# A change to a kernel

A Trainium2 kernel in Tile for eight cores. Each change is traced through the code before it is run; then its result is given, and at the end why.

## The inputs

From the reference program:

~~~python
kernel_name = 'mk_seq_preln_d1_jaxref_r8_60cff7'
_drawn_inputs = setup_float32
def setup_float32(seed: int=0):
    np.random.seed(seed)
    _w = jnp.asarray
    def _L0_attn_setup():
        import jax, jax.numpy as jnp
        import numpy as np
        D_MODEL, D_STATE, BATCH, SEQ_LEN = (128, 64, 4, 512)
        key = jax.random.key(0)
        k1, k2, k3, k4 = jax.random.split(key, 4)
        x = jax.random.normal(k1, (BATCH, SEQ_LEN, D_MODEL), dtype=jnp.float32)
        A = jax.random.normal(k2, (D_STATE, D_STATE), dtype=jnp.float32) * 0.01
        B = jax.random.normal(k3, (D_STATE, D_MODEL), dtype=jnp.float32) * 0.01
        C = jax.random.normal(k4, (D_MODEL, D_STATE), dtype=jnp.float32) * 0.01
        D = jnp.ones((D_MODEL,), dtype=jnp.float32)
        return {'x': x, 'A': A, 'B': B, 'C': C, 'D': D}
    _L0_attn_in = _L0_attn_setup()
    def _L0_ffn_setup():
        import jax, jax.numpy as jnp
        import numpy as np
        B, S, H, F, E = (1, 256, 128, 256, 8)
        def _swiglu(x, wg, wu, wd):
            return jax.nn.silu(x @ wg.T) * (x @ wu.T) @ wd.T
        key = jax.random.key(0)
        ks = jax.random.split(key, 8)
        sc = 1.0 / np.sqrt(H)
        scf = 1.0 / np.sqrt(F)
        return {'hidden_states': jax.random.normal(ks[0], (B, S, H), jnp.float32), 'gate_w': jax.random.normal(ks[1], (E, H), jnp.float32) * sc, 'shared_gate': jax.random.normal(ks[2], (F, H), jnp.float32) * sc, 'shared_up': jax.random.normal(ks[3], (F, H), jnp.float32) * sc, 'shared_down': jax.random.normal(ks[4], (H, F), jnp.float32) * scf, 'r_gate': jax.random.normal(ks[5], (E, F, H), jnp.float32) * sc, 'r_up': jax.random.normal(ks[6], (E, F, H), jnp.float32) * sc, 'r_down': jax.random.normal(ks[7], (E, H, F), jnp.float32) * scf}
    _L0_ffn_in = _L0_ffn_setup()
    _d = {'L0_attn_x': _L0_attn_in['x'], 'L0_attn_A': _L0_attn_in['A'], 'L0_attn_B': _L0_attn_in['B'], 'L0_attn_C': _L0_attn_in['C'], 'L0_attn_D': _L0_attn_in['D'], 'L0_ffn_gate_w': _L0_ffn_in['gate_w'], 'L0_ffn_shared_gate': _L0_ffn_in['shared_gate'], 'L0_ffn_shared_up': _L0_ffn_in['shared_up'], 'L0_ffn_shared_down': _L0_ffn_in['shared_down'], 'L0_ffn_r_gate': _L0_ffn_in['r_gate'], 'L0_ffn_r_up': _L0_ffn_in['r_up'], 'L0_ffn_r_down': _L0_ffn_in['r_down']}
    _x0 = _d['L0_attn_x']
    _d['L0_attn_x'] = jax.random.normal(jax.random.fold_in(jax.random.key(0), 1), (16, 512, 128), dtype=_x0.dtype)
    del _x0
    return _d
def setup_float32(seed=0):
    import zlib
    import numpy as np
    out = dict(_drawn_inputs(seed))
    spreads = {'L0_attn_D': (1.0, 0.2)}
    factors = {'L0_attn_A': 35.827, 'L0_attn_B': 4.788, 'L0_attn_C': 4.686}
    for name, (base, spread) in spreads.items():
        noise = np.random.default_rng([zlib.crc32(name.encode()), seed]).standard_normal(out[name].shape)
        drawn = base * np.exp(spread * noise) if base else spread * noise
        out[name] = jnp.asarray(drawn.astype(out[name].dtype))
    for name, factor in factors.items():
        out[name] = (out[name] * factor).astype(out[name].dtype)
    return out
def setup_inputs():
    return {k: jnp.asarray(v).astype(jnp.bfloat16) for k, v in setup_float32(0).items()}
~~~

## The kernel

This version passes the check below.

~~~python
from concourse import bass, mybir
from concourse.libnrt import (
    PhysicalAddress,
    get_dma_mask_from_physical,
    logical_to_physical_core_id,
)
BF = mybir.dt.bfloat16
F16 = mybir.dt.float16
F32 = mybir.dt.float32
I32 = mybir.dt.int32
AF = mybir.ActivationFunctionType
OP = mybir.AluOpType
AX = mybir.AxisListType
ET = mybir.EngineType
NE = 8
CAP = 64
CORES = 8
SHIFT = 319
BIG = 2048
def input_shard_spec():
    eight = ("core_a", "core_b", "hbm")
    four = ("core_b", "hbm")
    return {"L0_attn_x": (eight, None, None)} | {
        n: (four, None, None) for n in ("L0_ffn_r_gate", "L0_ffn_r_up", "L0_ffn_r_down")}
def phys_of(lg, node):
    return logical_to_physical_core_id(lg % 128, node, trn_type="TRN2")
def die_of(arm):
    rank = arm.logical % CORES
    base = arm.logical - rank
    first = rank - rank % 4
    return rank, base, first, [phys_of(base + first + i, arm.node_id_4) for i in range(4)]
def sent_by(arm):
    return sum(bin(get_dma_mask_from_physical(arm.pa.phys, to)).count("1") for to in die_of(arm)[3])
def kernel(tc, ins, outs):
    nc = tc.nc
    V, S, G, T, Y = nc.vector, nc.scalar, nc.gpsimd, nc.tensor, nc.sync
    x_in = ins["L0_attn_x"]
    out = outs[0]
    todo = []
    def at(t, fn, *a):
        todo.append((t, len(todo), fn, a))
    with (
        tc.sbuf_pool(name="sb", bufs=1) as sb,
        tc.tile_pool(name="psc", bufs=2, space=bass.MemoryType.PSUM) as psc,
        tc.tile_pool(name="psf", bufs=4, space=bass.MemoryType.PSUM) as psf,
        tc.tile_pool(name="psx", bufs=1, space=bass.MemoryType.PSUM) as psx,
        tc.sbuf_pool(name="rot", bufs=3) as rot,
    ):
        def st(name, shape, dt=BF):
            return sb.tile(shape, dt, name=name, tag=name)
        cnt = [0]
        def ps(pool, dt=F32):
            cnt[0] += 1
            t = pool.tile([128, 512], F32, name=f"ps{cnt[0]}", tag="t")
            return t[:] if dt == F32 else t[:].bitcast(dt)
        x_sb = st("x_sb", [128, 2, 2, 2, 128])
        for k, q in ((0, Y), (1, S)):
            q.dma_start(
                out=x_sb[:, k].rearrange("p s j d -> p s (j d)"),
                in_=x_in[:, k * 256:(k + 1) * 256, :].rearrange("s (p j) d -> p s (j d)", j=2),
            )
        own = st("own", [128, 2, 3, 256])
        for i, nm in enumerate(("L0_ffn_r_gate", "L0_ffn_r_up")):
            Y.dma_start(out=own[:, :, i], in_=ins[nm][:, :, :].rearrange("e (p j) h -> p e (j h)", j=2))
        Y.dma_start(out=own[:, :, 2], in_=ins["L0_ffn_r_down"][:, :, :].rearrange("e h f -> h e f"))
        Bn = st("Bn", [64, 128])
        Y.dma_start(out=Bn[:], in_=ins["L0_attn_B"][:, :])
        A = ins["L0_attn_A"]
        acol = st("acol", [128, 1])
        Y.dma_start(out=acol[:], in_=bass.AP(getattr(A, "tensor", A), 0, [[0, 2], [65, 64], [1, 1]]))
        C = ins["L0_attn_C"]
        Cn = st("Cn", [128, 128])
        Y.dma_start(out=Cn[:].rearrange("p (i c) -> p i c", i=2), in_=bass.AP(getattr(C, "tensor", C), 0, [[64, 128], [0, 2], [1, 64]]))
        Dcol = st("Dcol", [128, 1])
        Y.dma_start(out=Dcol[:], in_=ins["L0_attn_D"][:].rearrange("(p o) -> p o", o=1))
        gwn = st("gwn", [8, 128])
        Y.dma_start(out=gwn[:], in_=ins["L0_ffn_gate_w"][:, :])
        shr = st("shr", [128, 3, 256])
        for i, nm in enumerate(("L0_ffn_shared_gate", "L0_ffn_shared_up")):
            Y.dma_start(out=shr[:, i], in_=ins[nm][:, :].rearrange("(p j) h -> p (j h)", j=2))
        Y.dma_start(out=shr[:, 2], in_=ins["L0_ffn_shared_down"][:, :])
        epst = st("epst", [128, 1], F32)
        G.memset(epst[:], 1e-5)
        mhalf = st("mhalf", [128, 4], F32)
        G.memset(mhalf[:], -0.5)
        ones = st("ones", [128, 128])
        G.memset(ones[:], 1.0)
        onesh = st("onesh", [128, 128], F16)
        G.memset(onesh[:], 1.0)
        warm = st("warm", [128, 1], F32)
        S.activation(warm[:], epst[:], AF.Sqrt, bias=epst[:], scale=1.0)
        identb = st("identb", [128, 128], BF)
        G.affine_select(identb[:], ones[:], [[-1, 128]], OP.is_equal, 0.0, base=0, channel_multiplier=1)
        identh = st("identh", [128, 128], F16)
        G.affine_select(identh[:], onesh[:], [[-1, 128]], OP.is_equal, 0.0, base=0, channel_multiplier=1)
        us = st("us", [128, 128])
        G.affine_select(us[:], ones[:], [[1, 128]], OP.is_gt, 0.0, base=0, channel_multiplier=-1)
        w1 = st("w1", [128, 128])
        G.affine_select(w1[:], us[:], [[-1, 128]], OP.not_equal, -float(BIG), base=0, channel_multiplier=1)
        npi = st("npi", [128, 1], I32)
        G.iota(npi[:], [[0, 1]], base=SHIFT, channel_multiplier=-1)
        npm = st("npm", [128, 1], F32)
        eoff = st("eoff", [128, 4, 8])
        iota = st("iota", [128, 8, CAP], F16)
        ei = st("ei", [128, 4, 8], I32)
        ioi = st("ioi", [128, 8, CAP], I32)
        def consts_late():
            G.iota(ei[:], [[0, 4], [256, 8]], base=0, channel_multiplier=0)
            G.tensor_copy(eoff[:], ei[:])
            G.iota(ioi[:], [[256, 8], [1, CAP]], base=-BIG, channel_multiplier=0)
            G.tensor_copy(iota[:], ioi[:])
            G.tensor_copy(npm[:], npi[:])
            G.tensor_scalar(npm[64:128], npm[64:128], float(CAP - 256), None, OP.add)
        class LN:
            def __init__(self, nm, src, dst):
                self.src, self.dst = src, dst
                self.stt = st(nm + "st", [128, 4, 6], F32)
                self.mv = st(nm + "mv", [128, 4, 2], F32)
                self.std = st(nm + "std", [128, 4], F32)
                self.rstd = st(nm + "rstd", [128, 4], F32)
                self.nb = st(nm + "nb", [128, 4], F32)
            def stats(self, *js):
                for j in js:
                    V.bn_stats(self.stt[:, j], self.src(j))
            def aggr(self):
                for j in range(4):
                    V.bn_aggr(self.mv[:, j], self.stt[:, j])
            def sqrt(self):
                S.activation(self.std[:], self.mv[:, :, 1], AF.Sqrt, bias=epst[:], scale=1.0)
            def recip(self, nb=True):
                V.reciprocal(self.rstd[:], self.std[:])
                if nb:
                    V.scalar_tensor_tensor(self.nb[:], self.mv[:, :, 0], -1.0, self.rstd[:], OP.mult, OP.mult)
            def rsqrt_pool(self):
                G.tensor_scalar(self.std[:], self.mv[:, :, 1], 1e-5, None, OP.add)
                G.tensor_tensor(self.rstd[:], self.std[:], mhalf[:], OP.pow)
            def nbias_pool(self):
                G.tensor_tensor(self.nb[:], self.mv[:, :, 0], self.rstd[:], OP.mult)
                G.tensor_scalar(self.nb[:], self.nb[:], -1.0, None, OP.mult)
            def nbias(self):
                V.scalar_tensor_tensor(self.nb[:], self.mv[:, :, 0], -1.0, self.rstd[:], OP.mult, OP.mult)
            def apply(self, j, e):
                if e is S:
                    S.activation(self.dst(j), self.src(j), AF.Identity, bias=self.nb[:, j:j + 1], scale=self.rstd[:, j:j + 1])
                else:
                    e.tensor_scalar(self.dst(j), self.src(j), self.mv[:, j, 0:1], self.rstd[:, j:j + 1], OP.subtract, OP.mult)
        xn = st("xn", [128, 2, 4, 128])
        xnT = st("xnT", [128, 2, 2, 256])
        hT = st("hT", [128, 512])
        smallT = st("smallT", [128, 200])
        diagD = st("diagD", [128, 128])
        BT, CT, gwT = smallT[:, 0:64], smallT[:, 64:192], smallT[:, 192:200]
        X1 = [psx.tile([128, 512], F32, name=f"X1{s}", tag=f"X1{s}") for s in range(2)]
        x2n = st("x2n", [128, 2, 4, 128])
        x2nT = st("x2nT", [128, 2, 512])
        mine = [st(f"mine{i}", [128, 768]) for i in range(2)]
        Wsh = st("Wsh", [128, 768])
        Wall = [st(f"Wall{i}", [128, 4, 768]) for i in range(2)]
        def wgu(e, i, b):
            o = i * 256 + b * 128
            return Wsh[:, o:o + 128] if e == 8 else Wall[e % 2][:, e // 2, o:o + 128]
        def wdn(e, b):
            o = 512 + b * 128
            return Wsh[:, o:o + 128] if e == 8 else Wall[e % 2][:, e // 2, o:o + 128]
        Dc32 = st("Dc32", [128, 1], F32)
        def x1blk(k, m):
            c = (k * 2 + m % 2) * 128
            return X1[m // 2][:, c:c + 128]
        def small_b():
            tp = ps(psf, BF)
            T.transpose(tp[:, 0:64], Bn[:], identb[0:64, 0:64])
            S.copy(BT, tp[:, 0:64])
        def small_d():
            V.tensor_copy(Dc32[:], Dcol[:])
            V.tensor_scalar(diagD[:], identb[:], Dc32[:, 0:1], None, OP.mult)
        def small_c():
            tp = ps(psf, BF)
            T.transpose(tp[:, 0:128], Cn[:], identb[:])
            T.transpose(tp[:, 128:136], gwn[:], identb[0:8, 0:8])
            S.copy(smallT[:, 64:200], tp[:, 0:136])
        def x1_init(s):
            T.matmul(X1[s][:], identb[:], x_sb[:, :, s].rearrange("p k j d -> p k (j d)"), start=True, stop=False,
                     skip_group_check=True)
        def xn_T(k):
            tp = ps(psc, BF)
            for m in range(4):
                T.transpose(tp[:, m * 128:(m + 1) * 128], xn[:, k, m], identb[:])
            S.copy(xnT[:, k].rearrange("d s (p j) -> d s j p", j=2), tp[:, 0:512].rearrange("d (s j p) -> d s j p", s=2, j=2))
        bus = {}
        def bu(k):
            b = bus[k] = ps(psf if k else psc)
            for s in range(2):
                T.matmul(b[64 * s:64 * s + 64, 0:256], BT, xnT[:, k, s], start=True, stop=True)
        def scan(k, lo=0, hi=256):
            c = k * 256 + lo
            V.tensor_tensor_scan(hT[:, c:k * 256 + hi], acol[:, 0:1].to_broadcast([128, hi - lo]), bus[k][:, lo:hi],
                                 0.0 if c == 0 else hT[:, c - 1:c], OP.mult, OP.add)
        def dmm(k):
            for m in range(4):
                T.matmul(x1blk(k, m), xnT[:, k, m // 2].rearrange("d (p j) -> d j p", j=2)[:, m % 2], diagD[:],
                         start=False, stop=False, skip_group_check=True)
        def cmm(k):
            for j in range(2):
                for s in range(2):
                    hv = hT[64 * s:64 * s + 64, k * 256:(k + 1) * 256].rearrange("c (p j) -> c j p", j=2)
                    T.matmul(x1blk(k, 2 * s + j), hv[:, j], CT[64 * s:64 * s + 64], start=False, stop=False,
                             skip_group_check=True)
        x2tp = {}
        def x2_T(k, s):
            tp = x2tp[k, s] = ps(psc, BF)
            for j in range(2):
                T.transpose(tp[:, j * 128:(j + 1) * 128], x2n[:, k, 2 * s + j], identb[:])
        def x2_ev(k, s, e=S):
            (S.copy if e is S else V.tensor_copy)(x2nT[:, k, s * 256:(s + 1) * 256], x2tp[k, s][:, 0:256])
        class R:
            pass
        def logits(k, r, s):
            if s == 0:
                r.lgp = ps(psc)
            for m in (2 * s, 2 * s + 1):
                T.matmul(r.lgp[:, m * 8:(m + 1) * 8], x2nT[:, k, m * 128:(m + 1) * 128], gwT, start=True, stop=True)
        def top(k, r):
            lg = r.lgp[:, 0:32].rearrange("p (m e) -> p m e", m=4)
            r.mx = st(f"mx{k}", [128, 4], F32)
            V.tensor_reduce(r.mx[:], lg, AX.X, OP.max)
            r.oh = st(f"oh{k}", [128, 4, 8])
            V.tensor_tensor(r.oh[:], lg, r.mx[:].unsqueeze(2).to_broadcast([128, 4, 8]), OP.is_equal)
        def score(k, r):
            r.th = st(f"th{k}", [128, 4], F32)
            S.activation(r.th[:], r.mx[:], AF.Tanh, scale=0.5)
        def cums(k, r):
            r.cum = ps(psc)[:, 0:32].rearrange("p (m e) -> p m e", m=4)
            T.matmul(r.cum, identb[:], eoff[:], start=True, stop=False, skip_group_check=True)
            T.matmul(r.cum, w1[:], r.oh[:], start=False, stop=False, skip_group_check=True)
            T.matmul(r.cum.rearrange("p (s j) e -> p j s e", j=2)[:, 1], ones[:],
                     r.oh[:].rearrange("p (s j) e -> p j s e", j=2)[:, 0], start=False, stop=True, skip_group_check=True)
        def slots(k, r):
            r.slot = st(f"slot{k}", [128, 4], F32)
            V.tensor_reduce(r.slot[:], r.cum, AX.X, OP.min)
            r.slh = st(f"slh{k}", [128, 4], F16)
            V.tensor_reduce(r.slh[:], r.cum, AX.X, OP.min)
            r.sc = st(f"sc{k}", [128, 4], F32)
            V.tensor_scalar(r.sc[:], r.th[:], 0.5, 0.5, OP.mult, OP.add)
            r.P = st(f"P{k}", [128, 4, 8 * CAP])
            r.srow = st(f"srow{k}", [128, 512], F16)
            r.PT = [st(f"PT{k}{s}", [128, 4, 256]) for s in range(2)]
        def srows(k, r):
            srp = ps(psc)
            for m in range(4):
                T.matmul(srp[:, m * 128:(m + 1) * 128], r.slh[:, m:m + 1].to_broadcast([128, 128]), identh[:], start=True,
                         stop=True)
            S.activation(r.srow[:], srp, AF.Identity, bias=npm[:], scale=1.0)
        def mkP(k, r, s):
            for m in (2 * s, 2 * s + 1):
                V.tensor_scalar(r.P[:, m], iota[:].rearrange("p e r -> p (e r)"), r.slot[:, m:m + 1], r.sc[:, m:m + 1],
                                OP.is_equal, OP.mult)
        def mkPT(k, r, s):
            for c in range(4):
                V.tensor_scalar(r.PT[s][:, c], r.srow[:, s * 256:(s + 1) * 256], float(512 * c - BIG + SHIFT), None, OP.is_equal)
        def w_gu(src, dst):
            tp = ps(psf, BF)
            for i in range(2):
                for j in range(2):
                    o = i * 256 + j * 128
                    T.transpose(tp[:, o:o + 128], src[:, i, j * 128:(j + 1) * 128], identb[:])
            S.copy(dst[:, 0:512], tp[:, 0:512])
        def w_dn(src, dst):
            tp = ps(psf, BF)
            for j in range(2):
                T.transpose(tp[:, j * 128:(j + 1) * 128], src[:, 2].rearrange("d (q j) -> d j q", j=2)[:, j], identb[:])
            S.copy(dst[:, 512:768], tp[:, 0:256])
        def share(i):
            for arm in tc.SwitchCoreId([ET.Pool], n=512):
                rank, base, first, peers = die_of(arm)
                for to in peers:
                    pa = PhysicalAddress.from_phys(to)
                    cc.remote_dma(Wall[i][:, rank - first], mine[i][:], remote_sem=cc.sems[4 + i], pid=pa.pnc,
                                  routing_id=pa.rid, dma_engine_mask=get_dma_mask_from_physical(arm.pa.phys, to),
                                  local_sem=cc.sems[6])
                cc.wait_inc(cc.sems[4 + i], sent_by(arm), acquire=[Wall[i][:]])
        recv = [st(f"recv{q}", [128, 8, 256]) for q in range(4)]
        class F:
            pass
        def gather(f):
            f.gp = ps(psf)
            for j in range(2):
                m = f.s * 2 + j
                T.matmul(f.gp, x2n[:, f.k, m], f.r.P[:, m], start=(j == 0), stop=(j == 1))
        def gather_ev(f):
            f.xs = rot.tile([128, 8 * CAP], BF, name=f"xs{f.q}", tag="xs", bufs=2)
            S.copy(f.xs[:], f.gp)
        def sh_mm(f):
            f.sp = [ps(psf), ps(psf)]
            for i in range(2):
                for b in range(2):
                    T.matmul(f.sp[i][:, b * 256:(b + 1) * 256], wgu(8, i, b),
                             x2nT[:, f.k, f.s * 256:(f.s + 1) * 256], start=True, stop=True)
        def sh_silu(f):
            f.sg = rot.tile([128, 512], BF, name=f"sg{f.q}", tag="sg", bufs=2)
            S.activation(f.sg[:], f.sp[0], AF.Silu)
        def sh_mul(f):
            f.sa = rot.tile([128, 512], BF, name=f"sa{f.q}", tag="sa", bufs=2)
            V.tensor_tensor(f.sa[:], f.sg[:], f.sp[1], OP.mult)
        def sh_dn(f):
            for j in range(2):
                for b in range(2):
                    T.matmul(x1blk(f.k, f.s * 2 + j), f.sa[:, b * 256 + j * 128:b * 256 + (j + 1) * 128], wdn(8, b),
                             start=False, stop=False, skip_group_check=True)
        def gu_mm(f, c):
            f.gu[c] = ps(psf)
            for i in range(2):
                for e2 in range(2):
                    e = 2 * c + e2
                    for b in range(2):
                        o = ((i * 2 + e2) * 2 + b) * CAP
                        T.matmul(f.gu[c][:, o:o + CAP], wgu(e, i, b), f.xs[:, e * CAP:(e + 1) * CAP],
                                 start=True, stop=True)
        def silu_table():
            S.activation(warm[:], epst[:], AF.Silu)
        def gu_silu(f, c):
            f.rg[c] = rot.tile([128, 256], BF, name=f"rg{f.q}{c}", tag="rg", bufs=4)
            S.activation(f.rg[c][:], f.gu[c][:, 0:256], AF.Silu)
        def gu_mul(f, c):
            f.ra[c] = rot.tile([128, 256], BF, name=f"ra{f.q}{c}", tag="ra", bufs=4)
            V.tensor_tensor(f.ra[c][:], f.rg[c][:], f.gu[c][:, 256:512], OP.mult)
        def dn_mm(f, c):
            if c == 0:
                f.yp = ps(psc)
            for b in range(2):
                for e2 in range(2):
                    o = (e2 * 2 + b) * CAP
                    T.matmul(f.yp[64 * e2:64 * e2 + 64, c * 128:(c + 1) * 128], f.ra[c][:, o:o + CAP], wdn(2 * c + e2, b),
                             start=(b == 0), stop=(b == 1), skip_group_check=True)
        def y_ev(f):
            f.y = rot.tile([128, 512], BF, name=f"y{f.q}", tag="y", bufs=2)
            S.copy(f.y[:], f.yp)
        def ungather(f):
            for c in range(4):
                for j in range(2):
                    T.matmul(x1blk(f.k, f.s * 2 + j), f.r.PT[f.s][:, c, j * 128:(j + 1) * 128], f.y[:, c * 128:(c + 1) * 128],
                             start=False, stop=(c == 3), skip_group_check=True)
        def fin(f):
            S.copy(recv[f.q][:, 0], X1[f.s][:, f.k * 256:(f.k + 1) * 256])
        l1 = [LN(f"l1{k}", lambda m, k=k: x_sb[:, k, m // 2, m % 2], lambda m, k=k: xn[:, k, m]) for k in range(2)]
        l2 = [LN(f"l2{k}", lambda m, k=k: x1blk(k, m), lambda m, k=k: x2n[:, k, m]) for k in range(2)]
        r = [R(), R()]
        consts_late()
        at(2.4, l1[0].stats, 0, 1, 2, 3)
        at(2.9, x1_init, 0)
        at(3.2, l1[0].aggr)
        at(3.3, l1[0].sqrt)
        at(3.4, w_gu, own[:, 0], mine[0])
        at(3.45, w_dn, own[:, 0], mine[0])
        at(3.51, l1[1].stats, 0, 1)
        at(3.9, l1[0].recip, False)
        at(4.0, l1[0].apply, 3, G)
        for m in range(3):
            at(4.1 + m * .22, l1[0].apply, m, V)
        at(4.15, small_b)
        at(4.8, l1[1].stats, 2, 3)
        at(5.0, xn_T, 0)
        at(5.02, x1_init, 1)
        at(5.05, share, 0)
        at(5.2, l1[1].aggr)
        at(5.5, l1[1].sqrt)
        at(5.6, bu, 0)
        at(5.62, small_c)
        at(5.65, small_d)
        at(5.7, l1[1].recip, False)
        at(5.95, scan, 0)
        at(6.3, dmm, 0)
        at(6.35, l1[1].apply, 2, G)
        at(6.36, l1[1].nbias)
        at(6.4, l1[1].apply, 1, S)
        at(6.41, l1[1].apply, 3, S)
        at(6.5, l1[1].apply, 0, V)
        at(6.75, cmm, 0)
        at(8.2, share, 1)
        at(7.0, l2[0].stats, 0, 1, 2, 3)
        at(7.05, xn_T, 1)
        at(8.15, w_gu, own[:, 1], mine[1])
        at(8.16, w_dn, own[:, 1], mine[1])
        at(7.6, bu, 1)
        at(7.8, l2[0].aggr)
        at(8.1, l2[0].sqrt)
        at(8.7, l2[0].recip)
        for j in (0, 1):
            at(8.8 + j * .3, l2[0].apply, j, V)
            at(8.8 + j * .3, l2[0].apply, 2 + j, S)
        at(9.11, x2_T, 0, 0)
        at(9.41, x2_T, 0, 1)
        at(9.15, scan, 1)
        at(9.2, x2_ev, 0, 0, V)
        at(9.5, x2_ev, 0, 1, V)
        at(9.45, silu_table)
        at(9.61, logits, 0, r[0], 0)
        at(9.62, logits, 0, r[0], 1)
        at(9.63, dmm, 1)
        at(9.75, top, 0, r[0])
        at(9.9, score, 0, r[0])
        at(10.0, cums, 0, r[0])
        at(10.05, cmm, 1)
        at(10.1, w_gu, shr, Wsh)
        at(10.15, w_dn, shr, Wsh)
        at(10.2, slots, 0, r[0])
        at(10.5, mkP, 0, r[0], 0)
        at(10.6, l2[1].stats, 0, 1, 2, 3)
        at(10.7, l2[1].aggr)
        at(10.75, l2[1].rsqrt_pool)
        at(11.9, mkP, 0, r[0], 1)
        at(10.76, l2[1].nbias_pool)
        for j in (0, 1):
            at(14.21 + j * .02, l2[1].apply, j, V)
            at(13.7 + j * .02, l2[1].apply, 2 + j, S)
        at(13.8, srows, 0, r[0])
        at(14.5, x2_T, 1, 0)
        at(14.8, x2_T, 1, 1)
        at(14.7, x2_ev, 1, 0)
        at(14.9, x2_ev, 1, 1)
        at(15.01, logits, 1, r[1], 0)
        at(15.02, logits, 1, r[1], 1)
        at(15.05, top, 1, r[1])
        at(15.06, score, 1, r[1])
        at(15.35, cums, 1, r[1])
        at(15.36, slots, 1, r[1])
        at(18.7, srows, 1, r[1])
        D = 3.5
        for q in range(4):
            f = F()
            f.q, f.k, f.s = q, q // 2, q % 2
            f.r = r[f.k]
            f.gu, f.rg, f.ra = {}, {}, {}
            b = 12.2 + q * D
            if q > 1:
                at(b - D + 1.3, mkP, f.k, f.r, f.s)
            at(b + 3.3, mkPT, f.k, f.r, f.s)
            at(b, gather, f)
            at(b + .1, gather_ev, f)
            at(b + .3, sh_mm, f)
            at(b + .5, sh_silu, f)
            at(b + 1.4, sh_mul, f)
            for c in range(4):
                at(b + 1.1 + .3 * c, gu_mm, f, c)
                at(b + 1.4 + .3 * c, gu_silu, f, c)
                at(b + 1.7 + .35 * c, gu_mul, f, c)
                at(b + D + .05 + .02 * c, dn_mm, f, c)
            at(b + 2.4, sh_dn, f)
            at(b + D + .3, y_ev, f)
            at(b + D + 1.3, ungather, f)
            at(b + D + 1.9, fin, f)
        with tc.collective(replica_groups=[list(range(8))], shared_outs=[r[:] for r in recv] + [w[:] for w in Wall], sems=7) as cc:
            with tc.manual_schedule(engines={ET.PE, ET.DVE, ET.Activation, ET.Pool}):
                for _, _, fn, a in sorted(todo, key=lambda z: z[:2]):
                    fn(*a)
            for arm in tc.SwitchCoreId([ET.Pool, ET.SP], n=512):
                rank = arm.logical % CORES
                base = arm.logical - rank
                node = arm.node_id_4
                dst = phys_of(base, node)
                cc.wait_inc(cc.sems[6], 2 * sent_by(arm), acquire_for_writing=[m[:] for m in mine], block_collective=True)
                if rank:
                    pa = PhysicalAddress.from_phys(dst)
                    mask = get_dma_mask_from_physical(arm.pa.phys, dst)
                    for q in range(4):
                        cc.remote_dma(recv[q][:, rank], recv[q][:, 0], remote_sem=cc.sems[q],
                                      pid=pa.pnc, routing_id=pa.rid, dma_engine_mask=mask)
                else:
                    total = sum(bin(get_dma_mask_from_physical(phys_of(base + r, node), dst)).count("1") for r in range(1, CORES))
                    ov = out[:, :, :].rearrange("(r s) (k p j) d -> k s p r (j d)", s=2, k=2, j=2)
                    for q in range(4):
                        cc.wait_inc(cc.sems[q], total, acquire=[recv[q][:, 1:8]])
                        Y.dma_start(out=ov[q // 2, q % 2], in_=recv[q][:])
~~~

## The check

Each version is built for the chip and then run in the instruction-level simulator with its race detector on. The run must end, and the outputs must be finite and agree with the reference within bounds. A version can fail by a data race, a semaphore race, a deadlock, NaN or inf, wrong values, a read of memory that it has not written, or a refusal by the build. The simulator fills memory that was never written with NaN and refuses most reads of bytes that still belong to an earlier tile. Tile gives a tile its slot at its first write; tiles of one tag take their slots in the order in which the code first writes them, while other ready work may be reordered; a deadlock over slots is found when the kernel is built. The race detector takes semaphore waits and drains, with what follows from them, as order. Queue order serves between TensorE's matmuls and transposes, except in the row-tile case below; on another engine it does not order a compute instruction's write after an earlier compute instruction's read, whatever the distance. It also counts as data races, when nothing orders them, two engines on one PSUM bank and 32-partition quadrant, reads included; two matmuls from different row tiles of one tiling mode into one bank and quadrant; and two Pool instructions in which different Q7 cores both read or both write the same 16 partitions, the cores being counted from each operand's start partition. A wait on an engine's compute instruction covers its earlier compute instructions. Most reads of SBUF or PSUM bytes last written under another tensor's name are refused, padding included.

## Change 1, to the kernel above

~~~diff
--- before.py
+++ after.py
@@ -101,6 +101,8 @@
         G.iota(npi[:], [[0, 1]], base=SHIFT, channel_multiplier=-1)
         npm = st("npm", [128, 1], F32)
         eoff = st("eoff", [128, 4, 8])
+        iota2 = st("iota2", [128, 8, CAP], F16)
+        srow2 = st("srow2", [128, 2, 512], F16)
         iota = st("iota", [128, 8, CAP], F16)
         ei = st("ei", [128, 4, 8], I32)
         ioi = st("ioi", [128, 8, CAP], I32)
@@ -244,13 +246,54 @@
             r.P = st(f"P{k}", [128, 4, 8 * CAP])
             r.srow = st(f"srow{k}", [128, 512], F16)
             r.PT = [st(f"PT{k}{s}", [128, 4, 256]) for s in range(2)]
+        most = st("most", [1, 2, 16], F32)
+        def counts(k, r):
+            r.cn = ps(psc)[0:1, 0:16].rearrange("p (s e) -> p s e", s=2)
+            for j in range(2):
+                T.matmul(r.cn, ones[:, 0:1], r.oh[:].rearrange("p (s j) e -> p j s e", j=2)[:, j], start=(j == 0),
+                         stop=(j == 1), skip_group_check=True)
+        def counts_ev(k, r):
+            S.copy(most[:, k], r.cn.rearrange("p s e -> p (s e)"))
+        full = st("full", [1, 1], I32)
+        def flag():
+            V.tensor_reduce(full[:], most[:].rearrange("p k c -> p (k c)"), AX.X, OP.max)
+        over = {}
+        def load_flag():
+            over["n"] = nc.values_load(full[0:1, 0:1], engines=[ET.PE, ET.DVE, ET.Activation], min_val=0, max_val=256)
+        def overflow():
+            with tc.If(over["n"] > CAP):
+                V.tensor_copy(iota2[:], iota[:])
+                for k in range(2):
+                    V.tensor_copy(srow2[:, k], r[k].srow[:])
+                with tc.For_i(0, 256 // CAP - 1, 1):
+                    V.tensor_scalar(iota2[:], iota2[:], float(CAP), None, OP.add)
+                    V.tensor_scalar(srow2[:], srow2[:], -float(CAP), None, OP.add)
+                    for q in range(4):
+                        f = F()
+                        f.q, f.k, f.s = f"o{q}", q // 2, q % 2
+                        f.gu, f.rg, f.ra = {}, {}, {}
+                        f.r = R()
+                        f.r.slot, f.r.sc, f.r.srow = r[f.k].slot, r[f.k].sc, srow2[:, f.k]
+                        f.r.P = rot.tile([128, 4, 8 * CAP], BF, name=f"Po{q}", tag="Po", bufs=1)
+                        f.r.PT = {f.s: rot.tile([128, 4, 256], BF, name=f"PTo{q}", tag="PTo", bufs=1)}
+                        mkP(f.k, f.r, f.s, iota2)
+                        mkPT(f.k, f.r, f.s)
+                        gather(f)
+                        gather_ev(f)
+                        for c in range(4):
+                            gu_mm(f, c)
+                            gu_silu(f, c)
+                            gu_mul(f, c)
+                            dn_mm(f, c)
+                        y_ev(f)
+                        ungather(f)
         def srows(k, r):
             srp = ps(psc)
             for m in range(4):
                 T.matmul(srp[:, m * 128:(m + 1) * 128], r.slh[:, m:m + 1].to_broadcast([128, 128]), identh[:], start=True,
                          stop=True)
             S.activation(r.srow[:], srp, AF.Identity, bias=npm[:], scale=1.0)
-        def mkP(k, r, s):
+        def mkP(k, r, s, iota=iota):
             for m in (2 * s, 2 * s + 1):
                 V.tensor_scalar(r.P[:, m], iota[:].rearrange("p e r -> p (e r)"), r.slot[:, m:m + 1], r.sc[:, m:m + 1],
                                 OP.is_equal, OP.mult)
@@ -423,6 +466,13 @@
         at(15.06, score, 1, r[1])
         at(15.35, cums, 1, r[1])
         at(15.36, slots, 1, r[1])
+        at(15.4, counts, 1, r[1])
+        at(15.41, counts_ev, 1, r[1])
+        at(13.6, counts, 0, r[0])
+        at(13.65, counts_ev, 0, r[0])
+        at(15.45, flag)
+        at(19.0, load_flag)
+        at(19.05, overflow)
         at(18.7, srows, 1, r[1])
         D = 3.5
         for q in range(4):
~~~

### Trace

1. The diff, in order.
 - New tiles `iota2` [128,8,64] F16 and `srow2` [128,2,512] F16.
 - `most` [1,2,16] F32. `counts` takes one `psc` tile and issues two matmuls; `counts_ev` copies it with ScalarE.
 - `full` [1,1] I32, `flag` on VectorE, and `load_flag` into registers of PE, DVE and Activation.
 - `overflow`: `tc.If`, then `tc.For_i` over 3 trips, each running four groups. It uses tags "Po", "PTo" (bufs=1), "xs", "y" (bufs=2), "rg", "ra" (bufs=4), the pools `psf` and `psc`, and both X1 banks.
 - `mkP` gains a default argument `iota=iota`.
 - Seven `at` entries: 13.6, 13.65, 15.4, 15.41, 15.45, 19.0, 19.05.

2. Names and first writers. `iota` is bound before `def mkP`, so the default resolves. `iota2` and `srow2` are written by `V.tensor_copy` at the head of the If. Their sources are `iota` (in `consts_late`) and `r[k].srow`, written by `srows` at 13.8 and 18.7. `r[1].slot` comes at 15.36. Every source precedes 19.05.

3. `counts` shapes. `r.cn` is [1,2,8]. lhsT `ones[:, 0:1]` is [128,1] and rhs is oh viewed as [128,2,8], so K=128, M=1, N=16, which is 64 bytes in one bank. j=0 has start and j=1 has stop. All operands are bf16 into fp32 PSUM, which is legal. `most[:, 0]` and `most[:, 1]` are both written (13.65, 15.41) before `flag` at 15.45 reads all 32 values.

4. `flag` reduces fp32 counts of at most 256 into an int32 with max on the free axis, on one partition. The values are small integers and exact. `load_flag` names the three engines that have work inside the If; no `G.` call stands in `overflow`.

5. Is the branch taken? Each (k, s) group has 256 tokens over 8 experts, about 32 each with a spread near 5. A count over 64 is far out. The version without overflow handling passes, which fits with the branch not being taken. At run time the body is therefore probably skipped, but it is still traced, given slots and scheduled.

6. Does the time of `overflow` suit the accumulation? For q=0, b=12.2, so `fin` stands at 12.2+3.5+1.9 = 17.6, before 19.05. A taken branch would add to X1 after `recv[0][:, 0]` was copied, and q=0 would lose its overflow tokens. That is a real logical fault, but it shows in values only if the branch runs, which step 5 makes unlikely.

7. `psc` slots (2, tag "t"). `counts` k=0 at 13.6 is read at 13.65; the earlier `cums` tile was read at 10.2. `srows` 0 follows at 13.8. `counts` k=1 at 15.4 is read at 15.41, after `cums` 1 was read at 15.36. q=0's yp is first written at 15.75 and read at 16.0. `srows` 1 at 18.7 is read in the same call. At 19.05 no `psc` tile waits for a later reader; q=1's yp is first written at 19.25. Inside the body each yp is read by `y_ev` before the next group. These slots suffice.

8. `psf` slots (4). For q=1, b=15.7. The gather tile is read at 15.8 and the sp tiles by 17.1. The gu tiles are written at 16.8, 17.1, 17.4, 17.7, and their last reads by `gu_mul` fall at 17.4, 17.75, 18.1, 18.45. q=2 begins at 19.2. All four slots have had their readers by 19.05. Within the body gp is read by `gather_ev`, and each gu by `gu_mul` in its own trip of c. This closes too.

9. SBUF tags in `rot`, one at a time.
 - "xs", bufs=2: q=1's is last read by `gu_mm` at 17.7, before 19.05.
 - "rg", bufs=4: q=1's are last read by `gu_mul` at 18.45. Free.
 - "y", bufs=2: q=0's y is read by `ungather` at 12.2+3.5+1.3 = 17.0. q=1's y is first written at 15.7+3.5+.3 = 19.5, after the If. Free.
 - "Po" and "PTo", bufs=1: used only in the body, group after group, each read by `gather` or `ungather` before the next writer. Free.
 - "ra", bufs=4: continued in step 10.

10. Which "ra" tiles are live at 19.05? q=1 writes them in `gu_mul` at b+1.7+.35c: 17.4, 17.75, 18.1, 18.45. Their only reader is `dn_mm`, at b+D+.05+.02c: 15.7+3.5+.05 = 19.25, then 19.27, 19.29, 19.31. So at 19.05 all four "ra" slots hold q=1's tiles, written and not yet read.

11. What does the body ask for? Group o0, c=0: `gu_mul` does `f.ra[c] = rot.tile([128, 256], BF, ..., tag="ra", bufs=4)`, and `V.tensor_tensor(f.ra[c][:], ...)` is its first write. That is a fifth tile under a tag of four slots. It needs the slot of q=1's `ra[0]`, which is freed only after q=1's `dn_mm` c=0 on TensorE.

12. Can that `dn_mm` go ahead of the If? `sorted(todo, ...)` puts 19.05 before 19.25, and `tc.manual_schedule(engines={ET.PE, ET.DVE, ET.Activation, ET.Pool})` holds PE and DVE to the written order. The If is also one unit, with nothing from outside interleaved. So q=1's `dn_mm` is behind the whole If on PE, while the If holds a DVE write that waits for it. PE inside the block needs `f.ra[0]` for its own `dn_mm`. This is a cycle, independent of the run-time value of the flag, because slots are assigned when the kernel is built.

13. Does the kernel before the change avoid this? q=2 first writes "ra" at 19.2+1.7 = 20.9, after q=1's last `dn_mm` at 19.31. Only the insertion at 19.05 writes "ra" between q=1's writes and reads.

14. Space: the additions are 1 KiB (`iota2`), 2 KiB (`srow2`), 4 KiB (Po), 2 KiB (PTo) and a few small tiles, against totals far below 208 KiB. How the builder treats `values_load` or an If under a manual schedule is not printed, and no refusal is inferred from it.

15. Ranking. The slot cycle on tag "ra" is certain and is met at build. The early `fin` of q=0 needs a taken branch and comes later. The forecast is a deadlock over slots, found while the kernel is built.

Verdict before the run: it deadlocks (chance of passing: 4 in 100).

### Result

The version deadlocked.

~~~text
concourse.bass_interp.DeadlockException: Deadlock detected!
Tile rao00_5796 (needed by I-5754, BassTileConditionalBlock from kernel.py::264) is waiting for a slot of tag 'ra' of pool 'rot' (bufs=4); all of that tag's slots are held by ra10_5695, ra11_5720, ra12_5724, ra13_5730.
If the tiles on a line above must be live at the same time, raise bufs= for their tag or give some of them another tag.
Core 0, ins I-6141, InstMatmult from kernel.py::331 deadlocked waiting for instruction I-5754, BassTileConditionalBlock from kernel.py::264 to start in instruction I-6141
Core 0, ins I-6141, InstMatmult from kernel.py::331 deadlocked waiting for instruction I-6114, InstMatmult from kernel.py::359 to start in instruction I-6141
Core 0, ins I-6142, InstMatmult from kernel.py::331 deadlocked waiting for instruction I-6141, InstMatmult from kernel.py::331 to start in instruction I-6142
Core 0, ins I-6142, InstMatmult from kernel.py::331 deadlocked waiting for instruction I-6114, InstMatmult from kernel.py::359 to start in instruction I-6142
Core 0, ins I-6144, InstMatmult from kernel.py::375 deadlocked waiting for instruction I-6142, InstMatmult from kernel.py::331 to start in instruction I-6144
Core 0, ins I-6144, InstMatmult from kernel.py::375 deadlocked waiting for instruction I-6075, InstMatmult from kernel.py::375 to start in instruction I-6144
Core 0, ins I-6145, InstMatmult from kernel.py::375 deadlocked waiting for instruction I-6144, InstMatmult from kernel.py::375 to start in instruction I-6145
Core 0, ins I-6146, InstMatmult from kernel.py::375 deadlocked waiting for instruction I-6145, InstMatmult from /op
~~~

## Trying a fix

Steps 10 to 12 found it: rao00_5796, needed by the If I-5754, wants a slot of 'ra' (bufs=4) held by ra10_5695 to ra13_5730. The If must follow every group's `dn_mm`, and by step 6 precede every `fin`; only the end of the schedule supplies both.

~~~diff
--- before.py
+++ after.py
@@ -472,6 +472,6 @@
         at(13.65, counts_ev, 0, r[0])
         at(15.45, flag)
-        at(19.0, load_flag)
-        at(19.05, overflow)
+        at(29.0, load_flag)
+        at(29.05, overflow)
         at(18.7, srows, 1, r[1])
         D = 3.5
@@ -498,5 +498,5 @@
             at(b + D + .3, y_ev, f)
             at(b + D + 1.3, ungather, f)
-            at(b + D + 1.9, fin, f)
+            at(29.1 + .1 * q, fin, f)
         with tc.collective(replica_groups=[list(range(8))], shared_outs=[r[:] for r in recv] + [w[:] for w in Wall], sems=7) as cc:
             with tc.manual_schedule(engines={ET.PE, ET.DVE, ET.Activation, ET.Pool}):
~~~

For q=3, b is 22.7: `dn_mm` ends at 26.26, `y_ev` stands at 26.5 and `ungather` at 27.5. At 29.05 no tile of "ra", "rg", "xs", "y", `psf` or `psc` awaits an outside reader. The four `fin` copies at 29.1 to 29.4 then include any overflow sums. Space is unchanged. The remaining risk is a second fault in the register load, the If or its loop, which the deadlock hid from the run; it weighs moderately. Chance of passing: 73 in 100.

The patched version was refused by the build.

~~~text
ValueError: tc.If if_I-5986: instruction I-14947 in arm block tile_context_88_test_kernel_if_I-5986_true executes on engine Pool, but the condition value is only available on Activation, DVE, PE — engines without the condition value skip the If's arms entirely, so this work would never execute and anything synchronizing with it would deadlock at the join. Make the condition value available on Pool (e.g. values_load(..., engines=...) or alloc_registers(..., engines=...) that include it), or move this work out of the If.
~~~

### A second try, on top of the first

The first fault is gone: no slot deadlock is reported, and the build now reaches a fault that it hid. Instruction I-14947, in the true arm of if_I-5986, executes on Pool, while the condition exists only on Activation, DVE and PE. These are the three engines in `load_flag`'s `values_load(full[0:1, 0:1], ...)`. No line of `overflow` names `G`, so counting its compute engines, as step 4 did, was not enough. The likely source is `tc.For_i`, whose back edge by default drains and holds barriers over all engines; the message does not print the instruction. Such a barrier needs SP as well. A repair that keeps the loop inside the If has to give every engine that enters the loop the condition. Loading the flag on all five does so and keeps both the branch and the loop.

~~~diff
--- before.py
+++ after.py
@@ -260,5 +260,6 @@
         over = {}
         def load_flag():
-            over["n"] = nc.values_load(full[0:1, 0:1], engines=[ET.PE, ET.DVE, ET.Activation], min_val=0, max_val=256)
+            over["n"] = nc.values_load(full[0:1, 0:1], engines=[ET.PE, ET.DVE, ET.Activation, ET.Pool, ET.SP],
+                                       min_val=0, max_val=256)
         def overflow():
             with tc.If(over["n"] > CAP):
~~~

Pool and SP now hold the same value, so all five engines take or skip the arm together and can meet at the loop's barriers. The load stands after `flag` and both `share` calls, and before the final sends and stores, so no wait on a later entry arises. No tile is added. The risk is a further fault in building the loop or in handling the collective around it; that is moderate, since the refusal came late in the build. Chance of passing: 77 in 100.

The patched version passed the check.

The run confirms the patch as a whole, which cures both build faults; it was not run on a chip. It gives up the early places of the `fin` copies: all four now stand behind the last group. "Only the end of the schedule" and the If's "must follow every group's `dn_mm`" are false: own tags, or a place between 19.31 and q=2's first write at 20.9, would also avoid the cycle on "ra", with every `fin` still moved behind the If. "ends at 26.26" should read 26.31. SP's need and a taken branch remain unproven.

## Why change 1 failed

The rule for the deadlock comes from the message and the code: a block scheduled as one unit cannot start while a slot that it needs is freed only by an instruction ordered behind it. In the earlier kernel nothing wrote "ra" between 18.45 and q=2's first `gu_mul` at 20.9.

The second rule comes from the refusal: an engine without the condition value skips the arms, so each engine with an instruction in an arm, a generated one included, needs that value. The earlier kernel had no `tc.If` and no `tc.For_i`.

On a chip. The build stops while the instructions are being ordered, so no program exists and nothing reaches a chip.

The trace in hindsight. The forecast of a deadlock was right, by the real cause. Steps 10 to 12 decided it, and they hold. The recount gives 19.25 to 19.31 for the reads.

Step 4 is false where it says that `load_flag` names the three engines that have work inside the If: the first patched run was refused over a Pool instruction there, though `overflow` has no `G.` call. Step 14 left open how the build treats the If; the deadlock had hidden that refusal.

Step 5's untaken branch is an estimate, and no run shows which way the branch went. The patched version also mends step 6's fault in the written order, since `overflow` at 29.05 precedes the four `fin` copies at 29.1 to 29.4. A pass does not test that unless the branch runs.

To carry over. When a block is inserted at a time in a manually ordered schedule and reuses rotating tags, list for each tag the tiles already written whose last read is still to come at that time. If their number is already bufs, the block writes a new tile of that tag, and every freeing reader comes after the block on an engine that the block uses and the schedule orders, the build deadlocks. For a conditional block, also give the condition value to each engine that has an instruction inside, counting those that a loop may add.
